# A change to a kernel

A Trainium2 kernel in raw Bass. Each change is traced through the code before it is run; then its result is given, and at the end why.

## The inputs

From the reference program:

~~~python
kernel_name = 'mk_seq_postln_d1_jaxref_r8_17b564'
~~~

The reference program's inputs, by name, type and shape:

~~~text
L0_attn_x: float32 [16, 512, 128]
L0_attn_Wz: float32 [128, 256]
L0_attn_Win: float32 [128, 648]
L0_attn_Wzg: float32 [256, 512]
L0_attn_Wout: float32 [512, 128]
L0_attn_dt_bias: float32 [8]
L0_attn_A_log: float32 [8]
L0_attn_D_param: float32 [8]
L0_ffn_P_w: float32 [64, 128]
L0_ffn_U1: float32 [12, 64]
L0_ffn_U2: float32 [12, 64]
L0_ffn_U3: float32 [12, 64]
L0_ffn_W1: float32 [12, 512, 128]
L0_ffn_W2: float32 [12, 128, 512]
L0_ffn_b2: float32 [12, 128]
~~~

## The kernel

This version passes the check below. Parts that the changes do not touch are left out, as marked.

~~~python
from contextlib import ExitStack
import numpy as np
import concourse.bass as bass
from concourse import mybir
F32 = mybir.dt.float32
F32R = mybir.dt.float32r
I32 = mybir.dt.int32
U32 = mybir.dt.uint32
ALU = mybir.AluOpType
ACT = mybir.ActivationFunctionType
AX = mybir.AxisListType
P = 128
D = 128
NB, T = 16, 512
NC = T // P
H, HD, NS = 8, 64, 64
# ... lines 17 to 20 left out
E, TOPK = 12, 3
HID = 512
NH = HID // P
NG = E * D // T
# ... lines 25 to 30 left out
MIX_USES = (
    [("xT", "xT", 1), ("dwT", "dw3T", 1), ("dtB", "dt_raw", 1), ("BC", "BC", 1)]
    + [(f"z{k}", "silu", k + 1) for k in range(NK)]
    + [(f"X{c}", "Xd", c + 1) for c in range(2)] + [("G", "Gm", 1), ("rates", "ends", 1), ("X2", "Xd", 3)]
    + [(f"zg{q}", "zg", q + 1) for q in range(NQ)]
    + [("X3", "Xd", 4), ("st01", "state", 1), ("st2", "state", 2)]
    + [(f"y{q}", "gated", q + 1) for q in range(NQ)]
# ... lines 38 to 43 stand in the diff
)
START_BANK = {(0, f"zg{q}"): q for q in range(4)}
START_BANK.update({(0, f"X{c}"): c for c in range(4)})
START_BANK.update({(0, "z0"): 2, (0, "z1"): 3, (0, "lg"): 3, (0, "dwT"): 6, (1, "X2"): 0, (1, "X3"): 2, (1, "BC"): 0, (1, "dtB"): 1, (1, "z0"): 2, (1, "z1"): 3,
                   (1, "X0"): 0, (1, "X1"): 1, (1, "xT"): 4})
START_FREE = {(0, f"zg{q}"): ("Xd", 0, q + 1) for q in range(4)}
START_FREE.update({(0, "X2"): ("silu", 0, 1), (0, "X3"): ("silu", 0, 2), (0, "lg"): ("silu", 1, 2), (1, "X2"): ("Xd", 1, 1), (1, "X3"): ("silu", 1, 1), (1, "BC"): ("zg", 0, 1),
                   (1, "dtB"): ("zg", 0, 2), (1, "z0"): ("zg", 0, 3), (1, "z1"): ("zg", 0, 4),
                   (1, "X0"): ("BC", 1, 1), (1, "X1"): ("dt_raw", 1, 1)})
NX = 2
class Batch:
    def __init__(self, reg, off):
        self.reg, self.off = reg, off
    def prev(self):
        return Batch(self.reg, self.off - 1)
    def index(self):
        if self.reg is None:
            return self.off
        return self.reg + self.off if self.off else self.reg
# ... lines 63 to 66 left out
def layer_program(nc, x, Wz, Win, Wzg, Wout, dt_bias, A_log, D_param, P_w, U1T, U2T, U3T, W1T, W2T, b2, out):
    ctx = ExitStack()
    with ctx:
# ... lines 70 to 74 left out
        wbc_hi, wbc_lo = sb("wbc_hi", [P, 2 * NS], F32R), sb("wbc_lo", [P, 2 * NS], F32R)
# ... lines 76 to 83 left out
        x_in = sb("x_in", [P, NC, D])
        xT = sb("xT", [P, T])
        halves_at = nc.sbuf_base
        xT_hi, xT_lo = sb("xT_hi", [P, T], F32R), sb("xT_lo", [P, T], F32R)
        S_wide = nc.alloc_sbuf_tensor_at("S_wide", [P, 2, 2, NQ * HD], F32, offset=halves_at)
        BT, CT = sb("BT", [P, T]), sb("CT", [P, T])
        B_tok = sb("B_tok", [P, NC, NS])
        Xd = sb("Xd", [P, NC, DI])
        Gm = sb("Gm", [P, NC, P])
        Gh = [sb(f"Gh{n}", [P, NC, P]) for n in range(2)]
        Wt = sb("Wt", [P, 2, 2 * T])
        S, St = sb("S", [P, NC - 1, NQ * HD]), sb("St", [P, NQ * HD])
        S_last = S[:, 1:NC - 1, :]
        S_pad = [S_wide[:, 0], S_wide[:, 1], S_last]
        pw, ut = S[0:P_w.shape[0], 0, 0:D], S[0:P_w.shape[0], 0, D:2 * D]
# ... lines 99 to 105 stand in the diff
        Xde = Wt[:, :, :].rearrange("p a b -> p (a b)")[:, 0:(NC - 1) * DI].rearrange("p (c n) -> p c n", c=NC - 1)
        rows, bias_rows = sb("rows", [P, P]), sb("bias_rows", [P, 2, P], F32R)
        row_b = [sb(f"row_b{n}", [P, T]) for n in range(2)]
        dw_dram = nc.dram_tensor("dw_rows", (E, T), F32, kind="Internal").ap()
        dA_dram = nc.dram_tensor("dA_rows", (H, T), F32, kind="Internal").ap()
        cum_dram = nc.dram_tensor("cum_rows", (H, T), F32, kind="Internal").ap()
        fbuf = sb("fbuf", [P, 4, T])
# ... lines 113 to 117 left out
        sp_hi, sp_lo = sb("sp_hi", [P, NH, T], F32R), sb("sp_lo", [P, NH, T], F32R)
# ... lines 119 to 127 left out
        dw3 = fbuf[:, 3, T // 2:T // 2 + NC * E].rearrange("p (c e) -> p c e", c=NC)
# ... lines 129 to 134 left out
        ends = sb("ends", [P, (NC - 1) * H])
        total = sb("total", [P, NC * NQ])
        wbdt = sb("wbdt", [P, NS + H])
# ... lines 138 to 141 left out
        xb = [ctx.enter_context(nc.psum_tensor(f"mix_bank{n}", [P, T], F32)) for n in range(NX)]
        hb = [ctx.enter_context(nc.psum_tensor(f"exp_bank{n}", [P, T], F32)) for n in range(NH)]
        rb = ctx.enter_context(nc.psum_tensor("turn_bank", [P, T], F32))
        unit = ctx.enter_context(nc.psum_tensor("unit_bank", [P, T], F32))
        prods = {}
        def product(name, n, step=1, start=0, less=0):
            prods[name] = Product(ctx.enter_context(nc.semaphore(name)), name, n, step, start, less)
        for name, n in dict(
            ps_xT=1, xT=1, xT_lo=1, ps_dtB=1, dt_raw=1, dt_v=15, dt_s=2, dt_q=1, a_split=1, ps_BC=1, BC=1,
            ps_z=NK, tanh=NK, silu=NK, silu_hi=NK, silu_lo=NK, ps_X=NC, Xd=NC, ps_zg=NQ, zg=NQ,
            ps_dA=1, dA=1, ecum=1, ps_G=1, Gm=1, ps_ends=1, end_sum=1, ends=1, end_dt=1, Xde=NC - 1,
            ps_st=2, state_0=1, state=NC - 2, st_tmp=NC - 2, ctd=NQ, scan=H, G_dt=H, W=H,
            ps_yw=NQ, ps_ys=NQ, gated=NQ, ps_out=1, v=1,
            ln1_v=7, ln1_s=2, x1=1, ps_x1T=1, x1T=1, ps_lg=1, lg=1, rt_v=8, rt_s=1, dw=1, ps_dwT=1, dwT=1, dw3T=1, dw3=2,
            ps_h=E - 1, ps_h_full=NH, gelu=NH,
            gelu_hi=NH, gelu_lo=NH // 2, gelu_lo_v=NH // 2, ps_b2=1, acc=1,
            ps_y=NC * NG, comb=NC * (E + 1), ln2_v=7, ln2_s=2, o=1,
# ... lines 159 to 164 stand in the diff
        product("xw_lo", E + 1, less=1)
        for part in ("endA", "endB"):
            product(part + "_v", 7, 1, NB - 1)
            product(part + "_s", 2, 1, NB - 1)
            product(part + "_o", 1, 1, NB - 1)
            product(part + "_stored", 1, 16, NB - 1)
        product("x_in", 1, 16)
        product("stored", 1, 16)
        product("dw_out", 1, 16)
        product("rates_out", 2, 16)
        for n in range(2):
            product(f"row_in{n}", E // 2, 16, less=2 - n)
            product(f"seg_in{n}", H // 2, 16, 1)
            product(f"ctd_in{n}", NQ, 16)
# ... lines 179 to 183 left out
        def wait(eng, name, b, k=None):
            p = prods[name]
            v = (b.off - p.start) * p.n * p.step + ((p.n if k is None else k) - p.less) * p.step
            seen = waited.setdefault(id(eng), {})
            if (b.reg is None and v <= 0) or seen.get(name, -10**9) >= v:
                return
            seen[name] = v
            eng.wait_ge(p.sem, v if b.reg is None else b.reg * (p.n * p.step) + v)
            if eng is SP:
                alone(SP)
        def alone(eng):
            eng.nop(nofuse=True)
        def sig(name, ins):
            p = prods[name]
            p.done += 1
            ins.then_inc(p.sem, p.step)
# ... lines 200 to 203 left out
        def mm3(ps, pairs, start=True, stop=True, before=lambda j: None, onto=False):
            last = None
            n = len(pairs)
            for j, (s_hi, s_lo, m_hi, m_lo) in enumerate(pairs):
                before(j)
                nc.tensor.matmul(ps, s_hi, m_hi, start=start and j == 0, stop=False, skip_group_check=onto)
                nc.tensor.matmul(ps, s_hi, m_lo, start=False, stop=False, skip_group_check=onto)
# ... lines 211 to 216 stand in the diff
            if (b.off, use) in START_BANK:
                if (b.off, use) in START_FREE:
                    name, off, k = START_FREE[b.off, use]
                    wait(nc.tensor, name, Batch(None, off), k)
# ... lines 221 to 227 stand in the diff
                        before = u, Batch(None, i)
            if before:
                (name, reader, k), owner = before
                wait(nc.tensor, reader, owner.prev() if name == "dwT" else owner, k)
            return xb[n]
        def last_batch(b):
            return b.reg is None and b.off == NB - 1
        def hidden(b):
# ... lines 236 to 241 stand in the diff
            return xb[mix_number(b.off, use)]
        tok = lambda c: slice(c * P, (c + 1) * P)
        PE, DVE, AC, PO, SP = nc.tensor, nc.vector, nc.scalar, nc.gpsimd, nc.sync
        NCAST = 7
# ... lines 246 to 248 left out
        def round_rest(n, src, hi, lo):
            DVE.tensor_copy(hi, src).then_inc(sems["chain"], 1)
            DVE.wait_ge(sems["chain"], n)
            DVE.tensor_tensor(lo, src, hi.bitcast(F32), ALU.subtract).then_inc(sems["cast"], 1)
        def setup(eng):
            if eng is SP:
                SP.dma_start(x_in[:, :, :], x[0].rearrange("(c p) d -> p c d", p=P)).then_inc(prods["x_in"].sem, 16)
# ... lines 256 to 264 left out
                for r, u in enumerate((U1T, U2T, U3T)):
                    SP.dma_start(ut[:, r * E:(r + 1) * E], u[:, :]).then_inc(sems["small"], 16)
                load_w(SP, range(RING))
                SP.dma_start(acc[:, :, :], x_rows(Batch(None, 1))).then_inc(sems["x_first"], 16)
            if eng is PO:
# ... lines 270 to 275 left out
                PO.memset(rows[:, :], 0.0).then_inc(sems["pad"], 1)
                PO.memset(BT[:, :], 0.0).then_inc(sems["pad"], 1)
# ... lines 278 to 285 left out
            if eng is DVE:
                DVE.wait_ge(sems["win"], 16)
                DVE.wait_ge(sems["pad"], 1)
                round_rest(1, st_win[:, 0:2 * NS], wbc_hi[:, :], wbc_lo[:, :])
                DVE.tensor_copy(wbdt[:, 0:NS], st_win[:, 0:NS]).then_inc(sems["wbdt"], 1)
                DVE.tensor_copy(wbdt[:, NS:NS + H], st_win[:, 2 * NS:2 * NS + H]).then_inc(sems["wbdt"], 1)
# ... lines 292 to 296 left out
        def setup_z(eng):
            if eng is DVE:
                DVE.wait_ge(sems["wz"], 16)
                round_rest(2, st_wz, wz_hi[:, :], wz_lo[:, :])
                round_rest(3, st_win[:, 2 * NS + H:], wx_hi[:, :], wx_lo[:, :])
# ... lines 302 to 313 left out
        def setup_zg(eng):
# ... lines 315 to 317 left out
            if eng is DVE:
                DVE.wait_ge(sems["wzg_hi"], 1)
                DVE.scalar_tensor_tensor(wzg_lo[:, :, :], st_wzg, 0.5, wzg_hi[:, :, :].bitcast(F32),
                                         ALU.mult, ALU.subtract).then_inc(sems["cast"], 1)
# ... lines 322 to 326 left out
        late_stage = [acc[:, :, :].rearrange("p c d -> p (c d)"), x_in[:, :, :].rearrange("p c d -> p (c d)"),
                      seg_b[0][:, :], seg_b[1][:, :], x1T]
        def w_tile(k):
# ... lines 330 to 332 left out
            cols = slice(g * T, (g + 1) * T)
# ... lines 334 to 348 left out
        def load_w(eng, ks):
            for k in ks:
                at, landed, n = w_stage(k)
                if eng is SP:
# ... lines 353 to 358 left out
                    SP.dma_start(at, w_tile(k)[0]).then_inc(landed, 16)
        def split_w(eng, ks):
            for k in ks:
                _, hi, lo = w_tile(k)
                at, landed, n = w_stage(k)
                if k < NHP:
                    if eng is DVE:
                        DVE.wait_ge(landed, n)
                        DVE.tensor_copy(hi, at).then_inc(sems["w_hi_v"], 1)
                        DVE.wait_ge(sems["w_hi_v"], k + 1)
                elif eng is AC:
                    AC.wait_ge(landed, n)
                    AC.copy(hi, at).then_inc(sems["w_hi"], 1)
                if eng is (DVE if on_dve(k) else PO):
                    if k >= NHP:
                        eng.wait_ge(sems["w_hi"], k - NHP + 1)
                    eng.tensor_tensor(lo, at, hi.bitcast(F32), ALU.subtract).then_inc(sems["w_lo1" if on_dve(k) else "w_lo0"], 1)
        def load_b2(eng):
            if eng is PO:
                wait(PO, "state", Batch(None, 0))
                PO.memset(St[:, :], 0.0).then_inc(sems["b2_zero"], 1)
            if eng is SP:
                SP.wait_ge(sems["b2_zero"], 1)
                for part in range(3):
                    for c in range(NX2):
                        at = B2ROW + (part * NX2 + c) * E
                        SP.dma_start(St[at:at + E, c * D:(c + 1) * D], b2[:, :]).then_inc(sems["b2_in"], 16)
        def split_b2():
# ... lines 387 to 393 left out
            DVE.tensor_tensor(St[lo, :], St[lo, :], both(lo)[:, 0].bitcast(F32), ALU.subtract).then_inc(sems["b2_cut"], 1)
# ... lines 395 to 398 left out
        def first_weights_ready(eng, k=N1 - 1):
# ... lines 400 to 416 left out
        def router_product(eng):
            if eng is PE:
                PE.wait_ge(sems["small"], 16 * 4)
                PE.wait_ge(sems["pad"], 5)
                wait(PE, "Xd", Batch(None, 0), 1)
# ... lines 422 to 425 left out
        def mix_x(eng, b, early=False, parts=(0, 1)):
            if eng is PE:
                if early:
                    PE.wait_ge(sems["x_first"], 16)
                else:
                    wait(PE, "x_in", b)
                xs = acc if early else x_in
                ps = mix_bank(b, "xT")
                for c in range(NC):
                    last = PE.transpose(ps[:, tok(c)], xs[:, c, :], ident[:, :])
                sig("ps_xT", last)
            if eng is AC:
# ... lines 438 to 441 left out
                if 0 in parts:
                    AC.copy(xT_hi[:, :], bank_of("xT", b)[:, :])
                if 1 in parts:
                    sig("xT", AC.copy(xT[:, :], bank_of("xT", b)[:, :]))
            if eng is DVE:
                wait(DVE, "xT", b)
                wait(DVE, "ps_X" if early else "ps_yw", b.prev())
                sig("xT_lo", DVE.tensor_tensor(xT_lo[:, :], xT[:, :], xT_hi[:, :].bitcast(F32), ALU.subtract))
        def mix_dt(eng, b):
            if eng is PE:
                wait(PE, "xT", b)
                ps = mix_bank(b, "dtB")
                for c in range(NC):
                    last = PE.matmul(ps[:, c * P:c * P + NS + H], xT[:, tok(c)], wbdt[:, :], start=True, stop=True)
                sig("ps_dtB", last)
            ps = bank_of("dtB", b)[:, :].rearrange("p (c n) -> p c n", c=NC)
            e, u, den, one, m, q = (dt_s[:, n, :] for n in range(6))
            flat = delta[:, :, :].rearrange("p c h -> p (c h)")
            if eng is AC:
                wait(AC, "ps_dtB", b)
                wait(AC, "ps_st", b.prev())
                AC.copy(B_tok[:, :, :], ps[:, :, 0:NS])
                wait(AC, "G_dt", b.prev())
                sig("dt_raw", AC.copy(delta[:, :, :], ps[:, :, NS:NS + H]))
        def mix_step(eng, b, on=PO, table=True, parts=(0, 1)):
# ... lines 467 to 483 left out
            if eng is on and 0 in parts:
                wait(on, "dt_raw", b)
                step(on.tensor_tensor(delta[:, :, :], delta[:, :, :], bias_b[:, :].unsqueeze(1).to_broadcast([P, NC, H]),
                                      ALU.add))
                step(on.tensor_scalar(e, flat, 0.0, None, ALU.min))
                step(on.tensor_scalar(flat, flat, 0.0, None, ALU.max))
                step(on.tensor_tensor(e, e, flat, ALU.subtract))
            if eng is on and 1 in parts:
                wait(on, "dt_s", b, 1)
                alone(on)
                step(on.tensor_scalar(u, e, 1.0, None, ALU.add))
                step(on.tensor_scalar(den, u, -1.0, None, ALU.add))
                step(on.tensor_scalar(one, den, 0.0, None, ALU.is_equal))
                step(on.tensor_tensor(den, den, one, ALU.add))
# ... lines 498 to 504 left out
                step(on.tensor_tensor(q, q, one, ALU.add))
                step(on.tensor_tensor(flat, flat, q, ALU.add))
# ... lines 507 to 510 left out
                sig("a_split", on.tensor_tensor(a_lo, a, a_hi.bitcast(F32), ALU.subtract))
        def mix_bc(eng, b):
            if eng is PE:
                wait(PE, "xT_lo", b)
                ps = mix_bank(b, "BC")
# ... lines 516 to 526 stand in the diff
                wait(SP, "x1", b)
                sig("x_in", SP.dma_start(x_in[:, :, :], x_rows(Batch(b.reg, b.off + 1))))
        def x_rows(b):
            return x[b.index()].rearrange("(c p) d -> p c d", p=P) if b.reg is None else \
                x[bass.ds(b.index(), 1), :, :].rearrange("o (c p) d -> p (o c) d", p=P)
        def out_rows(b):
            return out[b.index()].rearrange("(c p) d -> p c d", p=P) if b.reg is None else \
                out[bass.ds(b.index(), 1), :, :].rearrange("o (c p) d -> p (o c) d", p=P)
        def mix_z(eng, b, ks=range(NK)):
            for k in ks:
                if eng is PE:
                    wait(PE, "xT_lo", b)
                    ps = mix_bank(b, f"z{k}")
                    w = slice(k * P, (k + 1) * P)
                    sig("ps_z", mm3(ps[:, :], [(wz_hi[:, w], wz_lo[:, w], xT_hi[:, :], xT_lo[:, :])]))
                if eng is AC:
                    wait(AC, "ps_z", b, k + 1)
                    wait(AC, "ps_yw", b.prev(), NQ - 1)
                    sig("tanh", AC.activation(silu[:, k, :], bank_of(f"z{k}", b)[:, :], ACT.Tanh, scale=0.5))
                if eng is DVE:
                    wait(DVE, "tanh", b, k + 1)
                    sig("silu", DVE.scalar_tensor_tensor(silu[:, k, :], silu[:, k, :], 1.0, bank_of(f"z{k}", b)[:, :],
                                                         ALU.add, ALU.mult))
        def mix_silu_split(eng, b, on=PO, ks=range(NK)):
            for k in ks:
                if eng is AC:
                    wait(AC, "silu", b, k + 1)
                    wait(AC, "ps_y", b.prev().prev())
                    sig("silu_hi", AC.copy(sp_hi[:, k, :], silu[:, k, :]))
                if eng is on:
                    wait(on, "silu_hi", b, k + 1)
                    sig("silu_lo", on.tensor_tensor(sp_lo[:, k, :], silu[:, k, :], sp_hi[:, k, :].bitcast(F32),
                                                    ALU.subtract))
        def mix_X(eng, b, cs, on=DVE):
            for c in cs:
                if eng is PE:
                    ps = mix_bank(b, f"X{c}")
                    sig("ps_X", mm3(ps[:, :], [(xT_hi[:, tok(c)], xT_lo[:, tok(c)], wx_hi[:, :], wx_lo[:, :])]))
                if eng is on:
                    wait(on, "ps_X", b, c + 1)
                    wait(on, "ps_yw", b.prev())
                    sig("Xd", (AC.copy if on is AC else DVE.tensor_copy)(Xd[:, c, :], bank_of(f"X{c}", b)[:, :]))
        def mix_zg(eng, b, ns=range(NQ)):
            for q in ns:
                if eng is PE:
                    ps = mix_bank(b, f"zg{q}")
                    w = slice(q * P, (q + 1) * P)
                    sig("ps_zg", mm3(ps[:, :], [(wzg_hi[:, k, w], wzg_lo[:, k, w], sp_hi[:, k, :], sp_lo[:, k, :])
                                                for k in range(NK)], before=lambda k: wait(PE, "silu_lo", b, k + 1)))
# ... lines 576 to 581 stand in the diff
            if eng is PE:
                wait(PE, "a_split", b)
                ps = mix_bank(b, "rates")
                sig("ps_dA", PE.transpose(ps[R1, 0:P], a_rows[:, :, :].rearrange("p h c -> p (h c)"), ident[:, :]))
            if eng is AC:
# ... lines 587 to 589 left out
                sig("dA", AC.activation(dA_t[R1, :], bank_of("rates", b)[R1, 0:P], ACT.Exp))
            if eng is DVE:
                wait(DVE, "dA", b)
                wait(DVE, "ends", b.prev())
                parts = bank_of("rates", b)[:, P:2 * P].rearrange("p (k x n) -> p k n x", k=2, x=2)
                sig("end_sum", DVE.tensor_reduce(a_sums[:, :, :, :].rearrange("p k c h -> p k (c h)"), parts, AX.X, ALU.add))
# ... lines 596 to 621 left out
        def seg_row(b, h):
            if first(b):
# ... lines 624 to 626 left out
        def start_row(b, q):
            wait(SP, "ps_ys", b if q >= 2 else b.prev(), q - 1 if q >= 2 else None)
            for j in range(2):
                sig(f"ctd_in{q % 2}", SP.dma_start(ctd[j * NS:(j + 1) * NS, q % 2, :],
                                                   cum_dram[2 * q + j, P:T].partition_broadcast(NS)))
        def mix_scores(eng, b):
            if eng is PE:
                wait(PE, "BC", b)
                ps = mix_bank(b, "G")
                for c in range(NC):
                    last = PE.matmul(ps[:, tok(c)], BT[:, tok(c)], CT[:, tok(c)], start=True, stop=True)
                sig("ps_G", last)
            if eng is AC:
# ... lines 640 to 645 stand in the diff
                ps = bank_of("rates", b)
                both = a_parts[:, :, :, :].rearrange("p x c h -> p (x c h)")
                PE.matmul(ps[:, P:P + 64], strict_r[:, :], both, start=True, stop=True)
                sig("ps_ends", PE.matmul(ps[:, P + 64:2 * P], one_r[:, :].to_broadcast([P, P]), both, start=True, stop=True))
            if eng is AC:
# ... lines 651 to 653 left out
                AC.activation(ends[:, :], a_sums[:, 0, 0:NC - 1, :].rearrange("p c h -> p (c h)"), ACT.Exp)
                for j in range(2):
                    n = slice(j * NS, (j + 1) * NS)
                    sums = a_sums[n, 1, :, :].rearrange("p c (q j) -> p j c q", j=2)
                    last = AC.activation(total[n, :].rearrange("p (c q) -> p c q", c=NC), sums[:, j], ACT.Exp)
                sig("ends", last)
            if eng is PO:
                wait(PO, "ends", b)
                flat = delta[:, 0:NC - 1, :].rearrange("p c h -> p (c h)")
                sig("end_dt", PO.tensor_tensor(ends[:, :], ends[:, :], flat, ALU.mult))
                wait(PO, "end_dt", b)
                alone(PO)
                for c in range(NC - 1):
                    wait(PO, "Xd", b, c + 1)
                    wait(PO, "silu_lo", b)
                    if b.reg is None and b.off == 1:
                        wait(PO, "xw_lo", b.prev(), 3)
                    sig("Xde", PO.tensor_tensor(
                        Xde[:, c, :].rearrange("p (h n) -> p h n", h=H), Xd[:, c, :].rearrange("p (h n) -> p h n", h=H),
                        ends[:, c * H:(c + 1) * H].unsqueeze(2).to_broadcast([P, H, HD]), ALU.mult))
        def mix_states(eng, b):
            N = NQ * HD
            place = (("st01", 0, 1), ("st01", N, 1), ("st2", 0, 2))
            if eng is PE:
                for c, (use, at, _) in enumerate(place):
                    if c != 1:
                        wait(PE, "Xde", b, 2 if c == 0 else 3)
                        ps = mix_bank(b, use)
                    xv = Xde[:, c, :].rearrange("p (q j n) -> p j q n", j=2, n=HD)
                    for j in range(2):
                        last = PE.matmul(ps[j * NS:(j + 1) * NS, at:at + N].rearrange("p (q n) -> p q n", n=HD),
                                         B_tok[:, c, :], xv[:, j], start=True, stop=True)
                    if c > 0:
                        sig("ps_st", last)
            if eng is PO and not first(b):
                wait(PO, "ps_X", b)
                if b.reg is None and b.off == 1:
                    wait(PO, "ps_ys", b.prev())
                    PO.memset(S_last, 0.0)
                sig("S_zero", PO.memset(S_wide[:, :, :, :], 0.0))
            if eng is AC and not first(b):
                wait(AC, "ps_st", b, 1)
                wait(AC, "S_zero", b)
                wait(AC, "ps_ys", b.prev())
                for j in range(2):
                    n = slice(j * NS, (j + 1) * NS)
                    copied = AC.copy(S_pad[0][n, j, :], bank_of("st01", b)[n, 0:N])
                sig("state_0", copied)
            if eng is DVE and first(b):
                for c, (use, at, k) in enumerate(place):
                    ps = bank_of(use, b)[:, at:at + N]
                    wait(DVE, "ps_st", b, k)
                    if c == 0:
                        sig("state_0", DVE.tensor_copy(S[:, 0, :], ps))
                        wait(DVE, "state_0", b)
                    else:
                        wait(DVE, "state", b, c - 1)
                        sig("st_tmp", DVE.tensor_tensor(groups(St[:, :]), groups(S[:, c - 1, :]), total_of(c), ALU.mult))
                        wait(DVE, "st_tmp", b, c)
                        sig("state", DVE.tensor_tensor(S[:, c, :], St[:, :], ps, ALU.add))
        def groups(v):
            return v.rearrange("p (q n) -> p q n", n=HD)
        def total_of(c, n=slice(0, P)):
            return total[n, c * NQ:(c + 1) * NQ].unsqueeze(2).to_broadcast([n.stop - n.start, NQ, HD])
        def mix_carry(eng, b):
            N = NQ * HD
            rows_of = [slice(j * NS, (j + 1) * NS) for j in range(2)]
            if eng is DVE:
# ... lines 722 to 724 left out
                ps0, ps1 = bank_of("st01", b)[:, 0:N], bank_of("st01", b)[:, N:2 * N]
                sig("st_tmp", DVE.tensor_tensor(groups(St[:, :]), groups(ps0), total_of(1), ALU.mult))
                wait(DVE, "st_tmp", b, 1)
                for j, n in enumerate(rows_of):
                    last = DVE.tensor_tensor(S_pad[1][n, j, :], St[n, :], ps1[n, :], ALU.add)
                sig("state", last)
                wait(DVE, "state", b, 1)
                for j, n in enumerate(rows_of):
# ... lines 733 to 735 left out
                wait(DVE, "st_tmp", b, 2)
                for j, n in enumerate(rows_of):
                    last = DVE.tensor_tensor(S_pad[2][n, j, :], St[n, :], bank_of("st2", b)[n, 0:N], ALU.add)
                sig("state", last)
# ... lines 740 to 746 stand in the diff
                    wait(AC, "W", b.prev())
                for c in range(NC):
                    last = AC.activation(G[:, c, :], Gm[:, c, :], ACT.Copy, scale=delta[:, c, h:h + 1])
                sig("G_dt", last)
        def mix_score_skip(eng, b, h):
            G = Gh[h % 2]
            if eng is DVE:
                wait(DVE, "G_dt", b, h + 1)
                flat = G[:, :, :].rearrange("p c t -> p (c t)")
                sig("G_skip", DVE.scalar_tensor_tensor(flat, unit[:, :], d_b[:, h:h + 1], flat, ALU.mult, ALU.add))
# ... lines 757 to 759 left out
        def mix_decay(eng, b, h):
            q, j = divmod(h, 2)
            W = Wt[:, q % 2, j * T:(j + 1) * T]
            if eng is DVE:
                if first(b):
# ... lines 765 to 770 left out
                sig("scan", DVE.tensor_tensor_scan(W, first_seg[h] if first(b) else seg_b[h % 2][:, :], unit[:, :], 0.0, ALU.mult, ALU.add))
            ahead = 4 if first(b) else 2
            if eng is SP and h + ahead < H:
                wait(SP, "scan", b, h + 1)
                if first(b) and h == 3:
# ... lines 776 to 778 left out
            if eng is PO:
                wait(PO, "scan", b, h + 1)
                wait(PO, "G_dt" if first(b) else "G_skip", b, h + 1)
                sig("W", PO.tensor_tensor(W, W, Gh[h % 2][:, :, :].rearrange("p c t -> p (c t)"), ALU.mult))
        def mix_from_start(eng, b, q):
            if eng is DVE:
                wait(DVE, f"ctd_in{q % 2}", b, 2 * (q // 2 + 1))
                wait(DVE, "BC", b)
                sig("ctd", DVE.tensor_tensor(ctd[:, q % 2, :], ctd[:, q % 2, :], CT[:, P:T], ALU.mult))
# ... lines 788 to 795 left out
        def mix_y_skip(eng, b, q):
            if eng is PE:
                ps = mix_bank(b, f"y{q}")
                PE.wait_ge(sems["diag"], 2)
                wait(PE, "Xd", b)
                for c in range(NC):
                    for j in range(2):
                        h = 2 * q + j
                        PE.matmul(ps[j * HD:(j + 1) * HD, tok(c)], Xd[:, c, h * HD:(h + 1) * HD],
                                  row_b[h // NC][:, tok(h % NC)], start=(c == 0), stop=False)
        def mix_y_within(b, q, opens):
            ps = mix_bank(b, f"y{q}") if opens else bank_of(f"y{q}", b)
            wait(PE, "W", b, 2 * q + 2)
            for c in range(NC):
                for j in range(2):
                    h = 2 * q + j
                    at = j * T + c * P
                    last = PE.matmul(ps[j * HD:(j + 1) * HD, tok(c)], Xd[:, c, h * HD:(h + 1) * HD],
                                     Wt[:, q % 2, at:at + P], start=False, stop=not opens and c == NC - 1)
            sig("ps_yw", last)
        def mix_y_carried(b, q, opens):
            ps = mix_bank(b, f"y{q}") if opens else bank_of(f"y{q}", b)
# ... lines 818 to 821 left out
            if not first(b):
                wait(PE, "S_zero", b)
            for c in range(1, NC):
                for j in range(2):
                    n = slice(j * NS, (j + 1) * NS) if first(b) else slice(0, P)
                    state = (S[n, c - 1] if first(b) else S_pad[c - 1][:, j])[:, q * HD:(q + 1) * HD]
                    last = PE.matmul(ps[j * HD:(j + 1) * HD, tok(c)], state,
# ... lines 829 to 838 left out
        def mix_y(eng, b, q):
            if eng is SP and q + 2 < NQ:
                start_row(b, q + 2)
            if eng is DVE:
# ... lines 843 to 845 left out
                sig("gated", DVE.tensor_tensor(zg[:, q, :], bank_of(f"y{q}", b)[:, :], zg[:, q, :], ALU.mult))
        def mix_out(eng, b):
# ... lines 848 to 855 left out
            if eng is DVE:
                wait(DVE, "ps_out", b)
                wait(DVE, "x_in", b)
                sig("v", DVE.tensor_tensor(x_in[:, :, :], bank_of("out", b)[:, :].rearrange("p (c d) -> p c d", c=NC),
                                           x_in[:, :, :], ALU.add))
        def norm_stats(eng, b, pre, src, cs=range(NC)):
# ... lines 862 to 872 left out
        def norm_root(eng, b, pre, cs=range(NC)):
# ... lines 874 to 879 left out
        def norm_apply(eng, b, pre, src, dst, done, before_write, cs=range(NC)):
# ... lines 881 to 898 left out
        def route_stats(eng, b, table=True):
# ... lines 900 to 905 left out
        def route_scale(eng, b):
            norm_apply(eng, b, "ln1", x_in, x1, "x1", lambda: wait(DVE, "acc", b.prev()))
# ... lines 908 to 918 left out
        def route_logits(eng, b, on=AC):
# ... lines 920 to 925 left out
            if eng is on:
# ... lines 927 to 930 left out
                sig("lg", (AC.copy if on is AC else DVE.tensor_copy)(lg[:, :, :].rearrange("p (c r) e -> p c (r e)", c=NC),
                                  bank_of("lg", b)[:, :].rearrange("p (c n) -> p c n", c=NC)[:, :, 0:NR * E]))
        def route_weights(eng, b):
            NGR = NC * NR
            wide3 = [P, NGR, E]
            if eng is DVE:
# ... lines 937 to 947 left out
                link(DVE, "rt_v", b, DVE.tensor_tensor(lg[:, :, :], lg[:, :, :], mx[:, :, 0:1].to_broadcast(wide3),
                                                       ALU.subtract), n)
# ... lines 950 to 953 left out
                link(DVE, "rt_v", b, DVE.tensor_tensor(hot[:, 0], hot[:, 0], hot[:, 1], ALU.add), n)
                link(DVE, "rt_v", b, DVE.tensor_tensor(hot[:, 0], hot[:, 0], hot[:, 2], ALU.add), n)
                wait(DVE, "rt_s", b)
                link(DVE, "rt_v", b, DVE.tensor_tensor(lg[:, :, :], lg[:, :, :], hot[:, 0], ALU.mult), n)
                link(DVE, "rt_v", b, DVE.tensor_reduce(ssum[:, :], lg[:, :, :], AX.X, ALU.add), n)
# ... lines 959 to 963 left out
                for r, dst in ((2, dw3), (0, dw1_cols.rearrange("p (e c) -> p c e", c=NC)), (1, dw2_new[:, :, :])):
# ... lines 965 to 967 left out
                    if first(b) and r == 0:
# ... lines 969 to 973 left out
                sig("dwr", DVE.tensor_tensor(dw3_cols[:, 1].bitcast(F32), dw3_x, dw3_cols[:, 0].bitcast(F32), ALU.subtract))
# ... lines 975 to 978 left out
        def spread_weight(eng, b, e):
            if eng is PE:
                PE.wait_ge(sems["dw0"], 1)
                if e < 2:
                    wait(PE, "zg", Batch(None, 1), e + 2)
                else:
                    wait(PE, "scan", b)
                for c in range(NC):
                    last = PE.transpose(spread_bank[e][:, tok(c)], dw1_cols[:, e * NC + c:e * NC + c + 1].to_broadcast([P, P]), ident[:, :])
                last.then_inc(sems["spread"], 1)
            if eng is AC:
                AC.wait_ge(sems["spread"], e + 1)
                AC.copy(wide[0], spread_bank[e][:, :]).then_inc(sems["weight0"], 1)
# ... lines 992 to 1006 left out
        def first_split(eng, b, e):
            at, src = (e + 2) % NH, wide[1] if e else rb[:, :]
            if eng is AC:
# ... lines 1010 to 1012 left out
                sig("xw_hi", AC.copy(sp_hi[:, at, :], src))
            if eng is DVE:
                wait(DVE, "xw_hi", b, e + 2)
                sig("xw_lo", DVE.tensor_tensor(sp_lo[:, at, :], src, sp_hi[:, at, :].bitcast(F32), ALU.subtract))
        def route_rows(eng, b):
            if eng is PE:
# ... lines 1019 to 1021 left out
                if first(b):
                    PE.wait_ge(sems["xw1"], 1)
                ps = mix_bank(b, "dwT") if first(b) else mix_bank(Batch(b.reg, b.off + 1), "dwT")
                alone(PE)
                for n in range(2):
                    last = PE.transpose(ps[:, tok(n)], dwpad[:, n, :].bitcast(F32), ident[:, :])
                sig("ps_dwT", last)
            if eng is AC:
                wait(AC, "ps_dwT", b)
                wait(AC, "dw_out", b.prev())
                sig("dwT", AC.copy(rows[0:E * NC, :], bank_of("dwT", b)[0:E * NC, 0:P]))
                wait(AC, "ps_b2", b.prev())
                sig("dw3T", AC.copy(bias_rows[:, :, :], bank_of("dwT", b)[:, 0:2 * P].rearrange("p (x t) -> p x t", x=2)))
            if eng is SP:
                wait(SP, "dwT", b)
                wait(SP, "xw", b.prev())
                sig("dw_out", SP.dma_start(dw_dram.rearrange("e (c t) -> (e c) t", t=P), rows[0:E * NC, :]))
                wait(SP, "dw_out", b)
                for e in (3,) if first(b) else (0, 1):
                    expert_weight(b, e)
# ... lines 1042 to 1046 left out
        def expert_row(eng, b, e):
            if eng is DVE and first(b) and e == 2:
# ... lines 1049 to 1063 left out
        def expert_split(eng, b, e, parts=(0, 1)):
            hi, lo = in_halves(b, e)
            early = slice(0, (NC - 1) * P)
            pieces = ((1, early), (2, tok(NC - 1))) if e == 0 else ((e + 2, slice(0, T)),)
            for k, (n, cols) in enumerate(pieces):
                if k not in parts:
                    continue
                if eng is AC:
# ... lines 1072 to 1078 left out
                    elif e >= 2 and (b.reg is not None or b.off < NB - 1):
                        wait(AC, "ps_zg", Batch(b.reg, b.off + 1))
                    sig("xw_hi", AC.copy(hi[:, cols], wide[e % 2][:, cols]))
                on = DVE if first(b) and e in LO_E else PO
                if eng is on:
                    wait(on, "xw_hi", b, n)
                    sig("xw_lo", on.tensor_tensor(lo[:, cols], wide[e % 2][:, cols], hi[:, cols].bitcast(F32),
                                                  ALU.subtract))
        def expert_in(eng, b, e):
            if eng is PE:
                hi, lo = in_halves(b, e)
                wait(PE, "xw_lo", b, e + 2)
                for hc in hidden(b) if e == E - 1 else range(NH):
# ... lines 1092 to 1094 left out
                    if first(b) and e == 0:
                        wait(PE, *(("Xd", Batch(None, 1), 3), ("Xd", Batch(None, 1), 3), ("Xd", Batch(None, 1), 4), ("lg", b))[hc])
                    if first(b) and e == 1:
                        PE.wait_ge(sems["scaled"], hc + 1)
                    w = slice(hc * P, (hc + 1) * P)
                    last = mm3(hb[hc][:, :], [(w1_hi[:, e, w], w1_lo[:, e, w], hi, lo)],
                               start=(e == 0), stop=(e == E - 1 or first(b) and e == 0), onto=first(b) and e > 0)
# ... lines 1102 to 1105 left out
        def expert_gelu(eng, b, part=range(NH)):
            for i in part:
                k = hidden(b)[i]
                g = zg[:, k, :] if last_batch(b) else wide[k % 2]
                if eng is AC:
                    wait(AC, "ps_h_full", b, i + 1)
                    if last_batch(b):
                        wait(AC, "ps_out", b)
# ... lines 1114 to 1120 left out
                lo = (sp_lo[:, k, :], g, sp_hi[:, k, :].bitcast(F32), ALU.subtract)
# ... lines 1122 to 1134 left out
        def expert_b2(eng, b):
            if eng is PE:
                wait(PE, "dw3T", b)
                wait(PE, "xw", b)
                for n in range(2):
                    cols = slice(n * NX2 * D, (n + 1) * NX2 * D)
                    last = PE.matmul(rb[:, cols], bias_rows[:, n, :],
                                     b2_tab[:, n * NX2:(n + 1) * NX2, :].rearrange("p c d -> p (c d)"), start=True, stop=True)
                sig("ps_b2", last)
            if eng is DVE:
# ... lines 1145 to 1147 left out
                sig("acc", DVE.tensor_tensor(acc[:, :, :], rb[:, :].rearrange("p (c d) -> p c d", c=NC), x1, ALU.add))
                wait(DVE, "acc", b)
        def expert_out(eng, b, c, gs=range(NG)):
            per = E + 1
            for g in gs:
                m = c * NG + g
                if eng is PE:
# ... lines 1155 to 1159 left out
                    w = slice(g * T, (g + 1) * T)
# ... lines 1161 to 1163 left out
                    sig("ps_y", mm3(hb[hidden(b)[m % NH]][:, :],
                                    [(sp_hi[:, k, tok(c)], sp_lo[:, k, tok(c)], w2_hi[:, k, w], w2_lo[:, k, w])
                                     for k in hidden(b)], before=gelu_ready))
                if eng is DVE:
                    wait(DVE, "ps_y", b, m + 1)
                    for s in range(EG):
# ... lines 1170 to 1176 left out
                        else:
                            sig("comb", DVE.scalar_tensor_tensor(dst, ps, w, dst, ALU.mult, ALU.add))
            if eng is DVE and NG - 1 in gs:
                wait(DVE, "comb", b, (c + 1) * per - 1)
                sig("comb", DVE.tensor_tensor(acc[:, c, :], acc[:, c, :], acc_odd[:, :], ALU.add))
# ... lines 1182 to 1193 left out
        def store_end(eng, b, pre, cs):
            if eng is SP:
                wait(SP, pre + "_o", b)
                cs = slice(cs[0], cs[-1] + 1)
                sig(pre + "_stored", SP.dma_start(out_rows(b)[:, cs, :], acc[:, cs, :]))
        def experts(eng, b, es, ahead):
            for e in es:
                while ahead[0] <= min(e + (3 if first(b) and e < E3 else 2), E - 1):
                    expert_prep(eng, b, ahead[0])
                    ahead[0] += 1
                expert_in(eng, b, e)
        def body(eng, b, front_next, norm_before=True):
            p, nxt = b.prev(), Batch(b.reg, b.off + 1)
# ... lines 1207 to 1216 stand in the diff
            if norm_before:
# ... lines 1218 to 1223 stand in the diff
                mix_X(eng, b, [3])
                norm_root(eng, p.prev(), "ln2")
            if norm_before or eng is not SP:
                expert_prep(eng, p, 2)
            expert_in(eng, p, 1)
            if not norm_before and eng is AC:
                wait(AC, "xw", p, 3)
                AC.copy(unit[:, :].rearrange("p (c t) -> p c t", c=NC), ident_c).then_inc(sems["unit"], 1)
# ... lines 1232 to 1237 left out
            if not norm_before:
                if eng is not SP:
                    expert_prep(eng, p, 4)
                split_w(eng, [N1 + 4])
                if eng is SP:
# ... lines 1243 to 1251 stand in the diff
            experts(eng, p, [2], ahead)
            mix_score_skip(eng, b, 0)
            mix_decay(eng, b, 0)
            mix_carry(eng, b)
# ... lines 1256 to 1320 left out
            if front_next:
# ... lines 1322 to 1325 left out
            if front_next and eng is PE:
# ... lines 1327 to 1329 left out
            if front_next and eng is not PE:
# ... lines 1331 to 1333 left out
            if front_next:
                mix_dt(eng, nxt)
                mix_bc(eng, nxt)
            expert_out(eng, p, 3, range(0, 1))
            if front_next:
# ... lines 1339 to 1347 stand in the diff
            expert_out(eng, p, 3, range(1, NG - 1))
            if front_next:
                mix_X(eng, nxt, [0, 1])
            expert_out(eng, p, 3, range(NG - 1, NG))
# ... lines 1352 to 1354 left out
        def start_pe(b, nxt):
# ... lines 1356 to 1374 left out
            mix_scores(PE, b)
            keep_busy(rb, 12)
            mix_states(PE, b)
# ... lines 1378 to 1400 left out
            mix_scores(PE, nxt)
# ... lines 1402 to 1416 left out
        def start_dve(b, nxt):
# ... lines 1418 to 1434 left out
            mix_states(DVE, b)
# ... lines 1436 to 1611 left out
        def program(eng):
            waited[id(eng)] = {}
            setup(eng)
            first_two = Batch(None, 0), Batch(None, 1)
# ... lines 1616 to 1625 left out
            body(eng, Batch(None, 1), True, norm_before=False)
            for i in range(2, NB - 1):
                body(eng, Batch(None, i), True)
            body(eng, Batch(None, NB - 1), False)
            mixture_alone(eng, Batch(None, NB - 1))
            if eng is SP:
                wait(SP, "endA_stored", Batch(None, NB - 1))
                wait(SP, "endB_stored", Batch(None, NB - 1))
        product("dwr", 1)
# ... lines 1635 to 1644 left out
        @block.scalar
        def _(eng):
            program(AC)
        @block.gpsimd
# ... lines 1649 to 1655 stand in the diff
           L0_attn_D_param, L0_ffn_P_w, L0_ffn_U1, L0_ffn_U2, L0_ffn_U3, L0_ffn_W1, L0_ffn_W2, L0_ffn_b2):
    import concourse.bacc as bacc
    from concourse.bass_utils import run_bass_kernel_spmd
    lay = np.ascontiguousarray
    w2 = np.asarray(L0_ffn_W2)
    arrays = dict(
        x=lay(L0_attn_x), Wz=lay(L0_attn_Wz), Win=lay(L0_attn_Win), Wzg=lay(L0_attn_Wzg), Wout=lay(L0_attn_Wout),
        dt_bias=lay(L0_attn_dt_bias), A_log=lay(L0_attn_A_log), D_param=lay(L0_attn_D_param), P_w=lay(L0_ffn_P_w),
        U1T=lay(np.asarray(L0_ffn_U1).T), U2T=lay(np.asarray(L0_ffn_U2).T), U3T=lay(np.asarray(L0_ffn_U3).T),
# ... lines 1665 to 1669 left out
    aps = [nc.dram_tensor("in_" + k, v.shape, mybir.dt.from_np(v.dtype), kind="ExternalInput").ap() for k, v in arrays.items()]
    res = nc.dram_tensor("result", (NB, T, D), F32, kind="ExternalOutput").ap()
    layer_program(nc, *aps, res)
    r = run_bass_kernel_spmd(nc, [{"in_" + k: v for k, v in arrays.items()}], core_ids=[0])
    return r.results[0]["result"]
~~~

## The check

Each version is built for the chip and then run in the instruction-level simulator with its race detector on. The run must end, and the outputs must be finite and agree with the reference within bounds. A version can fail by a data race, a semaphore race, a deadlock, NaN or inf, wrong values, a read of memory that it has not written, or a refusal by the build. The simulator fills memory that was never written with NaN and refuses most reads of bytes that still belong to an earlier tile. The race detector takes semaphore waits and drains, with what follows from them, as order. Queue order serves between TensorE's matmuls and transposes, except in the row-tile case below; on another engine it does not order a compute instruction's write after an earlier compute instruction's read, whatever the distance. It also counts as data races, when nothing orders them, two engines on one PSUM bank and 32-partition quadrant, reads included; two matmuls from different row tiles of one tiling mode into one bank and quadrant; and two Pool instructions in which different Q7 cores both read or both write the same 16 partitions, the cores being counted from each operand's start partition. A wait on an engine's compute instruction covers its earlier compute instructions. Most reads of SBUF or PSUM bytes last written under another tensor's name are refused, padding included.

## Change 1, to the kernel above

~~~diff
--- before.py
+++ after.py
@@ -38,6 +38,11 @@
     + [("out", "v", 1), ("lg", "lg", 1)]
 )
 MIX_USE = {u[0]: n for n, u in enumerate(MIX_USES)}
+MIX_LATER = (
+    MIX_USES[:MIX_USE["G"]] + [("rates", "ends", 1), ("G01", "Gm2", 1), ("G23", "Gm2", 2)] + MIX_USES[MIX_USE["X2"]:]
+)
+MIX_LATER[MIX_USE["BC"]] = ("BC", "B_lo", 1)
+LATER_USE = {u[0]: n for n, u in enumerate(MIX_LATER)}
 MIX_FIRST = (
     MIX_USES[:MIX_USE["X2"] + 1] + [("X3", "Xd", 4), ("st01", "state", 1), ("st2", "state", 2)]
     + MIX_USES[MIX_USE["st2"] + 1:]
@@ -99,7 +104,10 @@
         ctd = sb("ctd", [P, 2, T - P])
         dA_t, cum_t = sb("dA_t", [P, P]), sb("cum_t", [P, P])
         seg_b = [sb(f"seg_b{n}", [P, T]) for n in range(2)]
+        zg_at = nc.sbuf_base
         zg = sb("zg", [P, NQ, T])
+        BS = nc.alloc_sbuf_tensor_at("BS", [P, T], F32R, offset=zg_at)
+        CS = nc.alloc_sbuf_tensor_at("CS", [P, 2, T], F32R, offset=zg_at + 4 * T)
         dt_s = sb("dt_s", [P, 6, NC * H])
         silu = Wt[:, 0, :].rearrange("p (k t) -> p k t", k=NK)
         strict = zg[:, 0, 0:P]
@@ -159,6 +167,8 @@
         ).items():
             product(name, n)
         product("G_skip", H, 1, 1)
+        for name, n in dict(ps_G2=2, Gm2=2, B_hi=1, B_lo=1, C_hi=1, C_lo=1).items():
+            product(name, n, 1, 2)
         product("S_zero", 1, 1, 1)
         product("xw", E, less=2)
         product("xw_hi", E + 1, less=1)
@@ -211,6 +221,8 @@
                 last = nc.tensor.matmul(ps, s_lo, m_hi, start=False, stop=stop and j == n - 1, skip_group_check=onto)
             return last
         def mix_number(i, use):
+            if i >= 2:
+                return (LATER_USE[use] + i * len(MIX_LATER)) % NX
             n = MIX_USE[use] % NX
             return NX - 1 - n if i == 0 and use in ("BC", "dtB") else n
         def mix_bank(b, use):
@@ -221,7 +233,7 @@
                 return bank_of(use, b)
             n, before = mix_number(b.off, use), None
             for i in range(max(b.off - 1, 0), b.off + 1):
-                for u in MIX_USES if i else MIX_FIRST:
+                for u in MIX_LATER if i >= 2 else MIX_USES if i else MIX_FIRST:
                     if (i, u[0]) == (b.off, use):
                         break
                     if mix_number(i, u[0]) == n and (i, u[0]) not in START_BANK and not (i < 2 and u[0] == "dwT"):
@@ -236,6 +248,8 @@
             return (2, 3, 0, 1) if last_batch(b) else range(NH)
         def first(b):
             return b.reg is None and b.off == 0
+        def later(b):
+            return b.off >= 2
         def bank_of(use, b):
             if (b.off, use) in START_BANK:
                 return (hb + [rb] + xb)[START_BANK[b.off, use]]
@@ -516,11 +530,27 @@
                 sig("ps_BC", mm3(ps[:, :], [(wbc_hi[:, :], wbc_lo[:, :], xT_hi[:, :], xT_lo[:, :])]))
             if eng is AC:
                 wait(AC, "ps_BC", b)
-                wait(AC, "ps_G", b.prev())
+                wait(AC, "ps_G", b.prev() if b.off <= 2 else Batch(None, 1))
                 wait(AC, "ctd", b.prev())
-                AC.copy(BT[0:NS, :], bank_of("BC", b)[0:NS, :])
+                if later(b):
+                    wait(AC, "ps_out", b.prev())
+                    sig("B_hi", AC.copy(BS[0:NS, :], bank_of("BC", b)[0:NS, :]))
+                else:
+                    AC.copy(BT[0:NS, :], bank_of("BC", b)[0:NS, :])
                 AC.copy(CT[0:NS, :], bank_of("BC", b)[NS:2 * NS, :])
                 sig("BC", AC.copy(CT[NS:2 * NS, :], bank_of("BC", b)[NS:2 * NS, :]))
+            if eng is DVE and later(b):
+                wait(DVE, "BC", b)
+                wait(DVE, "B_hi", b)
+                sig("B_lo", DVE.tensor_tensor(BS[NS:2 * NS, :], bank_of("BC", b)[0:NS, :], BS[0:NS, :].bitcast(F32), ALU.subtract))
+        def mix_c_split(eng, b):
+            if eng is AC and later(b):
+                wait(AC, "BC", b)
+                wait(AC, "ps_out", b.prev())
+                sig("C_hi", AC.copy(CS[:, 0, :], CT[:, :]))
+            if eng is PO and later(b):
+                wait(PO, "C_hi", b)
+                sig("C_lo", PO.tensor_tensor(CS[:, 1, :], CT[:, :], CS[:, 0, :].bitcast(F32), ALU.subtract))
         def mix_load_next(eng, b):
             if eng is SP:
                 wait(SP, "ps_xT", b)
@@ -576,6 +606,7 @@
                 if eng is AC:
                     wait(AC, "ps_zg", b, q + 1)
                     wait(AC, "ps_out", b.prev())
+                    wait(AC, "ps_G2", b)
                     sig("zg", AC.copy(zg[:, q, :], bank_of(f"zg{q}", b)[:, :]))
         R1 = slice(0, H * NC)
         def mix_rates(eng, b, start=True):
@@ -640,6 +671,21 @@
                 wait(AC, "ps_G", b)
                 wait(AC, "G_dt", b.prev())
                 sig("Gm", AC.copy(Gm[:, :, :].rearrange("p c t -> p (c t)"), bank_of("G", b)[:, :]))
+        def mix_scores_half(eng, b, n):
+            use, cs = f"G{2 * n}{2 * n + 1}", slice(2 * n, 2 * n + 2)
+            if eng is PE:
+                wait(PE, "B_lo", b)
+                wait(PE, "C_lo", b)
+                ps = mix_bank(b, use)
+                for j in range(2):
+                    at = tok(2 * n + j)
+                    last = PE.matmul(ps[:, 2 * j * P:2 * (j + 1) * P].rearrange("p (k t) -> p k t", k=2), BS[:, at], CS[:, :, at],
+                                     start=True, stop=True)
+                sig("ps_G2", last)
+            if eng is DVE:
+                wait(DVE, "ps_G2", b, n + 1)
+                wait(DVE, "G_dt", b.prev())
+                sig("Gm2", DVE.tensor_reduce(Gm[:, cs, :], bank_of(use, b)[:, :].rearrange("p (c k t) -> p c t k", c=2, k=2), AX.X, ALU.add))
         def mix_ends(eng, b):
             if eng is PE:
                 wait(PE, "a_split", b)
@@ -740,7 +786,7 @@
         def mix_score_step(eng, b, h):
             G = Gh[h % 2]
             if eng is AC:
-                wait(AC, "Gm", b)
+                wait(AC, "Gm2" if later(b) else "Gm", b)
                 if h >= 2:
                     wait(AC, "W", b, h - 1)
                 else:
@@ -1207,10 +1253,10 @@
             ahead = [4]
             if norm_before:
                 expert_split(eng, p, 0, [1])
-                mix_scores(eng, b)
                 mix_silu_split(eng, b)
                 mix_rates(eng, b)
                 mix_ends(eng, b)
+                mix_scores_half(eng, b, 0)
             elif eng is PE:
                 wait(PE, "dw3T", p)
                 wait(PE, "Xd", b, 4)
@@ -1218,6 +1264,7 @@
                 expert_prep(eng, p, 1)
             if norm_before:
                 expert_in(eng, p, 0)
+                mix_scores_half(eng, b, 1)
                 mix_X(eng, b, [2])
                 expert_norm_stats(eng, p.prev())
                 mix_zg(eng, b)
@@ -1243,9 +1290,9 @@
                     wait(SP, "xw", p, 3)
                 load_w(eng, [N1 + 5, N1 + 6])
                 ahead = [6]
-            mix_states(eng, b)
             if norm_before or eng is not AC:
                 mix_score_step(eng, b, 0)
+            mix_states(eng, b)
             if not norm_before:
                 expert_prep(eng, p, 5)
                 load_w(eng, [N1 + 7])
@@ -1339,9 +1386,12 @@
                 mix_step(eng, nxt, table=False)
                 mix_z(eng, nxt)
                 if eng is AC:
+                    mix_c_split(AC, nxt)
                     AC.preload_act_table_set(LOG_EXP)
             expert_row(eng, b, 0)
             expert_split(eng, b, 0, [0])
+            if front_next and eng is PO:
+                mix_c_split(PO, nxt)
             if not front_next:
                 expert_row(eng, b, 1)
                 expert_split(eng, b, 0, [1])
@@ -1649,7 +1699,7 @@
         def _(eng):
             program(PO)
         for p in prods.values():
-            written = 1 if p.name.startswith("end") and p.start else 3 if p.name != "x_in" else 2
+            written = 1 if p.name.startswith("end") and p.start else 3 if p.name not in ("x_in", "ps_G", "Gm") else 2
             count = p.done + p.less
             assert count % p.n == 0 and count // p.n >= written, (p.name, p.done, p.n)
 def kernel(L0_attn_x, L0_attn_Wz, L0_attn_Win, L0_attn_Wzg, L0_attn_Wout, L0_attn_dt_bias, L0_attn_A_log,
~~~

### Trace

1. Hunks in order.
- MIX_LATER: drops G; orders rates, G01, G23; BC's last reader becomes B_lo.
- BS and CS alias zg at zg_at and zg_at + 4*T.
- New products ps_G2, Gm2, B_hi, B_lo, C_hi, C_lo, starting at batch 2.
- mix_number becomes batch dependent for i >= 2. The mix_bank search uses MIX_LATER. later() is added.
- mix_bc: B goes into BS for later batches. mix_c_split is new.
- zg copies wait on ps_G2. mix_scores_half is new. mix_score_step waits on Gm2.
- body: mix_scores becomes two halves after mix_ends, mix_states moves after mix_score_step, and mix_c_split calls are added.
- The final count check exempts ps_G and Gm.

2. Aliased bytes. zg is [P, 4, T] F32, so one q slice is 2048 bytes. BS covers slice 0. CS, [P, 2, T], covers slices 1 and 2. Nothing passes the end of zg. BS[0:64] is written by `AC.copy(BS[0:NS, :]`, and BS[64:128] by the B_lo subtract. CS[:, 0] is written by C_hi and CS[:, 1] by C_lo. The matmul reads BS and CS under those names after waits on B_lo and C_lo. The zg copies then rewrite all four slices under zg's own name. No read crosses a name.

3. Are old zg readers finished before BS and CS are written? For nxt, both AC writes carry `wait(AC, "ps_out", b.prev())`, the out product of the current batch, which comes after the gated values. The reverse direction, zg over BS/CS, is held by `wait(AC, "ps_G2", b)` with the full count 2, after both halves. On PE both halves precede mix_zg, so that wait is reachable.

4. Operands and arithmetic. The stationary operand is BS[:, at], 128 by 128 F32R. The moving operand is CS[:, :, at], [128, 2, 128]. The output is 256 fp32 columns, and two such outputs fill one 2 KiB bank. Each has start=True, so clearing bits for the second does not erase data of the first, as the Trainium skill's PSUM page states. Rows 0-63 give B_hi times C and rows 64-127 give B_lo times C, because CT holds C in both halves. The reduce sums k = 0 and 1, giving (B_hi+B_lo)(C_hi+C_lo). B_lo has one PSUM and one SBUF input, so the single-PSUM-input rule holds. The view "p c t k" puts k innermost and matches Gm[:, cs, :] as [P, 2, 128].

5. CT overwrite. AC's CT write for b+1 follows AC's C_hi read and PO's C_lo read for b. AC has since waited on ps_G2 for b, whose PE matmuls waited on C_lo, which waited on C_hi. Existing readers are covered by ctd. Closed.

6. Could the new waits cycle? AC issues C_hi after BC. PO issues C_lo near the end of the body. PE needs C_lo only in the next body, and DVE issues B_lo inside mix_bc(nxt) after BC. C_hi's ps_out wait is for the current batch, already issued. No cycle appears in printed lines. Products ps_G2 and Gm2 signal twice per batch from batch 2 on, matching n=2, start=2.

7. Moved mix_states. PE issues st01 and st2 after the score step, which has no PE branch in printed lines, so the PE order is unchanged. On AC the first G_dt moves ahead of state_0; it waits on Gm2, which was issued earlier. No cycle.

8. Bank numbers. NK is 2 (silu fills Wt[:, 0, :], 2T wide) and NQ is 4. MIX_USES has 4 + 2 + 2 + 2 + 1 + 4 + 1 + 2 + 4 + 2 = 24 entries. MIX_LATER replaces two entries by three, so it has 25. With NX = 2, `(LATER_USE[use] + i * len(MIX_LATER)) % NX` changes parity with every batch. Seam between 1 and 2: lg(1) is 23 % 2 = 1 and xT(2) is 50 % 2 = 0. Seam between 2 and 3: lg(2) is 74 % 2 = 0 and xT(3) is 75 % 2 = 1. Alternation continues, and the search in mix_bank uses the same lists.

9. Does every writer/reader pair name the same batch index? Most pairs use b on both sides: BC, dtB, z, X, zg, rates, G01, st and y. The dwT pair does not. PE in route_rows: `ps = mix_bank(b, "dwT") if first(b) else mix_bank(Batch(b.reg, b.off + 1), "dwT")`. AC: `AC.copy(rows[0:E * NC, :], bank_of("dwT", b)[0:E * NC, 0:P])`, and dw3T likewise reads `bank_of("dwT", b)`. The old numbering was independent of i for i >= 1, so the indices b and b+1 met in one bank.

10. By hand, with dwT at index 1.
- b=0: both use START_BANK 6. Correct.
- b=1: PE uses i=2, (1 + 50) % 2 = 1. AC uses i=1, 1 % 2 = 1. Correct.
- b=2: PE uses i=3, (1 + 75) % 2 = 0. AC uses i=2, (1 + 50) % 2 = 1. They differ.
- b=8: PE (1 + 225) % 2 = 0, AC (1 + 200) % 2 = 1. They differ.
- b=15: PE (1 + 400) % 2 = 1, AC (1 + 375) % 2 = 0. They differ.
bank_of ends in `return xb[mix_number(b.off, use)]`, and START_BANK has no entry for batch 2 or more, so nothing corrects this.

11. Consequence at b=2. PE transposes dwpad into bank 0, and AC waits on ps_dwT but copies bank 1. In list order bank 1 then holds xT(3), finite and written. Those values go to rows, to dw_dram as routing weights, and to bias_rows for the b2 product. The expert mixture of batch 2 and nearly all after it is scaled by transposed inputs instead of router weights.

12. Is it also a race? The next PE writer of bank 1 is dtB(3), which waits on reader xT(3), not on dw3T(2). If AC issues the xT copy before the dwT copy, dtB's matmul and AC's stray read are unordered on one bank. If AC copies dwT first, the xT wait orders them. The AC order stands in left-out lines 1322-1333, so the race is possible but not settled. The wrong bank holds on either order.

13. Weighing. The aliasing, waits and arithmetic of the score split hold in the printed lines. The odd list length breaks the b / b+1 pairing of dwT from batch 2 on, with certainty. The forecast is finite wrong outputs, with a data race between dtB and the stray read as the next most likely report.

Verdict before the run: it gives wrong values (chance of passing: 4 in 100).

### Result

The version failed with a data race.

~~~text
PsumBankConflict: PSUM bank conflict (core 0): Activation READ(mix_bank1) and the earlier PE WRITE(mix_bank1) both use PSUM bank 1, partitions 0-31, and nothing orders them: the earlier instruction is PE instruction #1093 and engine Activation is only synchronized with PE instructions through #1089.
Prior Instruction I-2957 :  PE Matmult out=[dt.float32@mix_bank1_set+384:[[512, 128], [1, 72]]] in=[dt.float32@wbdt_set:[[72, 128], [1, 72]], dt.float32@xT_set+384:[[512, 128], [1, 128]]] start_tensor_calc=True stop_tensor_calc=True tile_size=(128, 128) tile_position=(0, 0)  update:S[ps_dtB]++1
Current Instruction I-16846 : ACT TensorCopy wait:S[dw_out]>=32 out=[dt.float32@rows_set:[[128, 48], [1, 128]]] in=[dt.float32@mix_bank1_set:[[512, 48], [1, 128]]]  update:S[dwT]++1
~~~

## Trying a fix

Steps 9, 10 and 12 found it: `dw_out`>=32 marks the batch-2 `dwT` copy. Its Activation read of `mix_bank1` meets PE #1093, the `ps_dtB` matmul of batch 3, while its transposes used bank 0. Both AC copies must name PE's batch.

~~~diff
--- before.py
+++ after.py
@@ -1075,8 +1075,9 @@
             if eng is AC:
                 wait(AC, "ps_dwT", b)
+                ps = bank_of("dwT", b if first(b) else Batch(b.reg, b.off + 1))
                 wait(AC, "dw_out", b.prev())
-                sig("dwT", AC.copy(rows[0:E * NC, :], bank_of("dwT", b)[0:E * NC, 0:P]))
+                sig("dwT", AC.copy(rows[0:E * NC, :], ps[0:E * NC, 0:P]))
                 wait(AC, "ps_b2", b.prev())
-                sig("dw3T", AC.copy(bias_rows[:, :, :], bank_of("dwT", b)[:, 0:2 * P].rearrange("p (x t) -> p x t", x=2)))
+                sig("dw3T", AC.copy(bias_rows[:, :, :], ps[:, 0:2 * P].rearrange("p (x t) -> p x t", x=2)))
             if eng is SP:
                 wait(SP, "dwT", b)
~~~

Both copies now read the bank PE transposed into: bank 6 of the start list for batch 0, otherwise the number of b + 1. For batch 2 that is bank 0, where `ps_dwT` orders the read, and `BC` of batch 3, the next user, already waits on `dw3T` of batch 2. Index 16 in the last batch is plain arithmetic. No wait or count changes. The remaining risk is a second fault in the untested score split or in left-out lines. Chance of passing: 80 in 100.

The patched version passed the check.

The pass confirms that both AC copies now read the bank PE filled, and that no second fault in the score split fails this check; the patched version was not run on a chip. The patch cures the fault: `ps_dwT` and the `dw3T` bank wait already cover the bank now read. It gives up no overlap and no part of the change. The two copies were not tested separately.

## Why change 1 failed

The deciding rule is one engine per bank and quadrant at a time, from the message and the Trainium skill's PSUM page. Before the change, `MIX_USE[use] % NX` gave b and b + 1 the same bank from batch 1 on, so the existing bank waits guarded AC's read. A chip would be harmed: the copy takes other data as routing weights in any order, and a real overlap raises `PSUM_COLLISION` (not run).

The trace in hindsight. Steps 9 to 11 found the real cause, and step 12 even named the racing pair. The error is the ranking in step 13: wrong values were put first because they are certain on every order. The race detector acts while the program runs, whereas values are compared only once outputs exist, so a race that occurs is met first.

Step 12 left the order open: "the race is possible but not settled". The exact AC calls are not printed, but there was evidence for the race. `MIX_USES` begins `("xT", "xT", 1), ("dwT", "dw3T", 1)`, and the bank search takes list order as the order of use. That makes AC's xT copy before its dwT copy the likely order, and dtB needs only the former. The message settles it: the last dtB matmul of batch 3, which waits on `xT`, comes before AC's dwT copy. Step 11 is therefore off on the data: columns 0 to 71 of the bank that AC copied already held dtB(3), not xT(3). Step 1 is off on a side point: the count check does not exempt `ps_G` and `Gm`, but lowers their minimum from 3 to 2. Wrong values and race are one defect; the patched version has neither the wrong bank nor the race.

To carry over. When a rotating bank number becomes dependent on the batch, compare the batch index that writer and reader pass for each use. A read sent to the wrong bank also escapes that bank's reuse waits, so a race may be reported before any value is compared.
